# A change to a kernel

A Trainium2 kernel in raw Bass. Each change is traced through the code before it is run; then its result is given, and at the end why.

## The inputs

The reference program's inputs, by name, type and shape:

~~~text
L0_attn_x: float32 [4, 512, 128]
L0_attn_W_in: float32 [128, 512]
L0_attn_conv_w: float32 [256, 4]
L0_attn_conv_b: float32 [256]
L0_attn_W_x: float32 [256, 33]
L0_attn_dt_w: float32 [256]
L0_attn_dt_b: float32 [256]
L0_attn_A_log: float32 [256, 16]
L0_attn_D: float32 [256]
L0_attn_W_out: float32 [256, 128]
L0_ffn_Wp: float32 [128, 128]
L0_ffn_bp: float32 [128]
L0_ffn_We: float32 [8, 128, 128]
L0_ffn_be: float32 [8, 128]
L0_ffn_Vg: float32 [8, 128, 64]
L0_c: float32 [4, 128]
L0_wmod: float32 [128, 768]
~~~

## The kernel

This version passes the check below. Parts that the changes do not touch are left out, as marked.

~~~python
from contextlib import ExitStack
import numpy as np
import concourse.bass as bass
from concourse import mybir
ALU = mybir.AluOpType
ACT = mybir.ActivationFunctionType
AX = mybir.AxisListType.X
F32 = mybir.dt.float32
BF16 = mybir.dt.bfloat16
P = 128
NB = 4
T = 512
NT = T // P
DI = 256
NH = DI // P
NS = 16
KC = 4
NE = 8
RV = 64
NP3 = 3
NPART = NS * NP3 + NP3
C_AT = 64
EPS = 1e-5
SMALL = {"selE": NE, "conv_b": NH, "dt_w": NH, "dt_b": NH, "D": NH, "A_log": NH * NS, "conv_w": NH * KC, "low": 8, "sel": NS + 1, "tri": NE * NE}
EARLY = ["vec_ln1", "act_rstd1", "vec_xn1", "pe_xT", "act_hT"]
HEAD = EARLY + ["pe_x0", "pe_x1", "act_x0", "act_x1", "vec_c0", "act_t0", "vec_x0", "vec_c1", "act_t1", "vec_x1",
                "pe_ssm", "act_hi", "vec_u", "act_mid", "sp_c", "vec_parts", "pe_delta", "act_soft", "vec_soft",
                "soft_sum", "soft_add", "delta_x"]
LEAD = {"vec_ln1": -6, "act_rstd1": -5, "vec_xn1": -4, "pe_xT": -2, "act_hT": -2,
        "pe_x0": 0, "act_x0": 0, "vec_c0": 0.5, "pe_x1": 0.6, "act_x1": 0.6, "act_t0": 1, "vec_c1": 1, "pe_z0": 1,
        "vec_x0": 2, "act_t1": 2, "act_z0": 2, "vec_z0": 2, "vec_x1": 2, "pe_z1": 3, "act_z1": 3, "vec_z1": 3,
        "pe_ssm": 4, "act_hi": 4, "sp_c": 4, "vec_u": 5, "act_mid": 6, "vec_parts": 7, "pe_delta": 8, "act_soft": 8,
        "vec_soft": 9, "soft_sum": 9.5, "soft_add": 10, "delta_x": 11}
LAG = {"vec_y": 1, "pool_g": 2, "pe_wout": 5.4, "vec_x2": 5.6, "act_rstd2": 6.6, "vec_xn2": 7.4, "pe_xT2": 9, "act_h2T": 9,
       "pe_r0": 10, "act_r0": 10, "pe_r1": 11, "act_r1": 11, "pe_r2": 12, "act_r2": 12, "pe_r3": 13, "act_r3": 13,
       "vec_clamp": 14, "act_sqrt": 15, "vec_gate1": 16, "act_gexp": 17, "vec_gate2": 18, "pe_wT": 20, "act_wT": 20,
       "pe_o": 21}
for _e in range(NE):
    LAG |= {f"pe_b{_e}": 21 + _e, f"vec_h{_e}": 21 + _e}
    if _e >= 2:
        LAG[f"pe_a{_e - 2}"] = 21 + _e
LAG |= {f"pe_a{NE - 2}": 29, f"pe_a{NE - 1}": 30, "vec_out": 31, "pool_out": 31, "sp_out": 31}
FIT = [0.95, 0.75, 0.48]
SETUP = {"pe_z0": 0, "pe_z1": 0, "act_z0": 0, "vec_z0": 0, "act_z1": 0, "vec_z1": 0, "pe_gate0": 4, "pe_gate1": 4, "vec_gates": 5, "pool_wog": 6, "pe_V0": 8, "pe_V1": 8, "vec_V": 9}
def plan():
    steps = [[] for _ in range(NB * NS)]
    for name, n in SETUP.items():
        steps[n].append((name, 0))
    for q in range(NB - 1):
        fit = FIT[q]
        for name, n in LAG.items():
            steps[NS * (q + 1) + int(n * fit)].append((name, q))
    for q in range(1, NB):
        for name, n in LEAD.items():
            steps[max(NS * (q - 1) + int(n), 0)].append((name, q))
    order = [("modulate", 0)] + [(name, 0) for name in HEAD] + [("first", 0)]
    for s, pieces in enumerate(steps):
        order += [("scan", s), *pieces]
    return order + [("last", 0)] + [(name, NB - 1) for name in LAG]
C_AHEAD = 4
AHEAD = 3
BEHIND = 3
NG = 3
W9_AT = 32
def bank_plan(order, shared_banks):
    uses, turn = {}, []
    for name, q in order:
        if name in shared_banks:
            count, sem, per, first = shared_banks[name]
            for i in range(count):
                k = len(turn)
                before = turn[k - NG] if k >= NG else None
                uses.setdefault((name, q), []).append((k % NG, before))
                turn.append((sem, per * q + first + i))
    return uses
def adaln_mamba_experts(nc, x, W_in, smalls, W_x, W_out, We_Wp, be_bp, VgT, cT, wmod, eye, C_dram, out):
    order = plan()
    with ExitStack() as ctx:
        def sb(name, shape, dt=F32):
            return ctx.enter_context(nc.sbuf_tensor(name, shape, dt))
        def ps(name, shape):
            return ctx.enter_context(nc.psum_tensor(name, shape, F32))
        ND, NX, NHB, NPB, NC, NW = 4, 4, 4, 4, 5, 3
        def sem(name):
            return ctx.enter_context(nc.semaphore(name))
# ... lines 86 to 89 left out
        (c_in, wm_in, ident_in, small_in, win_in, wx_in, wo_in, v_in, w9_in, b9_in) = map(sem, (
            "c_in", "wm_in", "ident_in", "small_in", "win_in", "wx_in", "wo_in", "v_in", "w9_in",
            "b9_in"))
# ... lines 93 to 103 left out
            "xT_done", "hT_ready", "x_done", "z_done", "xin_ready", "tap_done", "conv_done",
            "xth_ready", "xconv_ready", "zth_ready", "zgate_ready"))
        (ssm_done, C_rows_ready, C_stored, hi_ready, rest_ready, mid_ready, parts_ready, delta_done,
         dabs_ready, softin_half, softin_ready, dexp_ready, dw1_ready, dcor_ready, dlog_ready,
         dsum_ready, delta_ready, dx_ready) = map(sem, (
            "ssm_done", "C_rows_ready", "C_stored", "hi_ready", "rest_ready", "mid_ready",
            "parts_ready", "delta_done", "dabs_ready", "softin_half", "softin_ready", "dexp_ready",
            "dw1_ready", "dcor_ready", "dlog_ready", "dsum_ready", "delta_ready", "dx_ready"))
        (Bps_ready, dA_half, dA_ready, dBx_ready, scan_done, prod_ready, nsum_done) = map(sem, (
            "Bps_ready", "dA_half", "dA_ready", "dBx_ready", "scan_done", "prod_ready",
            "nsum_done"))
        (y_ready, yg_ready, wout_done, x2_ready, xT2_done, h2T_ready) = map(sem, (
            "y_ready", "yg_ready", "wout_done", "x2_ready", "xT2_done", "h2T_ready"))
# ... lines 117 to 122 left out
            "gs_ready", "gr_ready", "rw_ready", "msk_ready", "keep_ready", "fw_ready", "sw_ready",
            "swz_ready", "rsw_ready", "w_ready", "w_hi_ready", "w_part0", "w_rest_ready",
            "w_mid_ready", "w_part1", "w_parts_ready", "wT_done", "wTp_ready", "wT_ready"))
        (o_start, b_done, wh_ready, a_done, acc_ready, out_ready, stored) = map(sem, (
            "o_start", "b_done", "wh_ready", "a_done", "acc_ready", "out_ready", "stored"))
        normT_done = [xT_done, xT2_done]
        shared_banks = {
            "pe_xT": (1, hT_ready, 1, 1), "pe_x0": (1, conv_done, 2, 1), "pe_x1": (1, conv_done, 2, 2),
            "pe_z0": (1, zgate_ready, 2, 1), "pe_z1": (1, zgate_ready, 2, 2), "pe_ssm": (1, rest_ready, 1, 1),
            "pe_delta": (1, softin_ready, 1, 1), "pe_wout": (1, x2_ready, 1, 1), "pe_xT2": (1, h2T_ready, 1, 1),
            "pe_wT": (1, wT_ready, 1, 1), **{f"pe_b{e}": (1, wh_ready, NE, e + 1) for e in range(NE)},
            "pe_gate0": (1, gates_read, 2, 1), "pe_gate1": (1, gates_read, 2, 2),
            "pe_V0": (1, M_ready, 2, 1), "pe_V1": (1, M_ready, 2, 2),
# ... lines 136 to 138 left out
        Win = sb("Win", [P, 2 * DI])
# ... lines 140 to 144 left out
        convb, dtw, dtb, Dsk = (part_of[k] for k in ("conv_b", "dt_w", "dt_b", "D"))
# ... lines 146 to 153 left out
        A = sb("A", [P, NH, NS])
        Wo = sb("Wo", [P, NH, P])
        Wog = sb("Wog", [P, NB, NH, P])
        W9 = sb("W9", [P, (NE + 1) * P])
        b9 = sb("b9", [W9_AT + NE + 1, P])
        V = sb("V", [RV, NE, P])
        M = sb("M", [P, NE, P])
        c_sb = sb("c_sb", [P, NB])
        c_th = sb("c_th", [P, NB])
# ... lines 163 to 166 left out
        mod1 = sb("mod1", [P, 4, NB])
# ... lines 168 to 174 left out
        lnv = sb("lnv", [P, 2, NT])
        rstd = sb("rstd", [P, 2, NT])
        xn = sb("xn", [P, 2, NT, P])
        hT = sb("hT", [P, T])
        h2T = sb("h2T", [P, NB, T])
        xch = sb("xch", [P, NH, T])
        th = sb("th", [P, NH, T])
        xconv = sb("xconv", [P, 2, NH, T])
# ... lines 183 to 186 left out
        dexp = sb("dexp", [P, NH, T])
        drel = sb("drel", [P, NH, T])
        dlog = sb("dlog", [P, NH, T])
        dw1 = sb("dw1", [P, NH, T])
        delta = sb("delta", [P, 2, NH, T])
        dx = sb("dx", [P, 2, NH, T])
# ... lines 193 to 225 left out
        wT9_all = sb("wT9_all", [P, T])
        wT9 = wT9_all[0:W9_AT + NE + 1, :]
        wh = sb("wh", [P, NW, T])
        graw = wT9_all
        acc = sb("acc", [P, NT, P])
        gsgn = acc[:, :, :].rearrange("p j o -> p (j o)")
        Bps = [ps(f"Bps{i}", [P, T]) for i in range(2)]
        Yps = ps("Yps", [P, NH, T])
        Ops = ps("Ops", [P, T])
        G = [ps(f"G{i}", [P, T]) for i in range(NG)]
# ... lines 236 to 248 left out
        def _(sp):
            for dst, src, landed in loads:
                sp.dma_start(dst, src).then_inc(landed, 16)
            def load_C(s):
                sp.wait_ge(C_stored, 16 * (s // NS + 1))
                if s >= NC:
                    sp.wait_ge(prod_ready, s - NC + 1)
                sp.dma_start(C_sb[:, s % NC], C_dram[s // NS, s % NS].partition_broadcast(P)
                             ).then_inc(C_in[s % NC], 16)
            for name, q in order:
                if name == "sp_c":
                    sp.wait_ge(C_rows_ready, q + 1)
                    sp.dma_start(C_dram[q], C_rows).then_inc(C_stored, 16)
                elif name == "first":
                    for s in range(C_AHEAD):
                        load_C(s)
                elif name == "scan":
                    if q + C_AHEAD <= last_s:
                        load_C(q + C_AHEAD)
                elif name == "sp_out":
                    sp.wait_ge(out_ready, q + 1)
                    sp.dma_start(out[q].rearrange("(j p) i -> p j i", p=P), x_sb[:, q]).then_inc(stored, 16)
            sp.wait_ge(stored, 16 * NB)
        def soft_sum(eng, q):
            eng.wait_ge(dcor_ready, q + 1)
            eng.wait_ge(dlog_ready, q + 1)
            eng.tensor_tensor(dlog[:, :, :], dlog[:, :, :], dw1[:, :, :], ALU.subtract).then_inc(dsum_ready, 1)
        def soft_add(eng, q):
            eng.wait_ge(dsum_ready, q + 1)
            eng.wait_ge(softin_ready, q + 1)
            if q >= 2:
                eng.wait_ge(dA_ready, NS * (q - 1))
            eng.tensor_tensor(delta[:, q % 2], dlog[:, :, :], drel[:, :, :], ALU.add).then_inc(delta_ready, 1)
        def delta_x(eng, q):
            eng.wait_ge(delta_ready, q + 1)
            eng.wait_ge(xconv_ready, 2 * (q + 1))
            if q >= 2:
                eng.wait_ge(dBx_ready, NS * (q - 1))
            eng.tensor_tensor(dx[:, q % 2], delta[:, q % 2], xconv[:, q % 2], ALU.mult).then_inc(dx_ready, 1)
        @block.gpsimd
        def _(pool):
            pool.memset(w41[:, :, :], 0.0).then_inc(w41_clear, 1)
            pool.wait_ge(w41_clear, 1)
            pool.memset(w41[:, :, W9_AT + NE:], 1.0).then_inc(w41_one, 1)
            for i in range(ND):
                pool.memset(dA[:, i, :, 0:1], 0.0).then_inc(reset_ready, 1)
            pool.wait_ge(small_in, 16)
            pool.tensor_copy(sel[:, :], selc).then_inc(sel_ready, 1)
            pool.tensor_copy(selE[:, :], part_of["selE"]).then_inc(sel_ready, 1)
            pool.wait_ge(wo_in, 16)
            pool.tensor_scalar(Wo[:, :, :], Wo[:, :, :], 0.5, 1.0, ALU.mult, ALU.mult).then_inc(Woh_ready, 1)
            for name, q in order:
                if name == "scan":
                    s = q
                    pool.wait_ge(scan_done, s + 1)
                    pool.wait_ge(C_in[s % NC], 16 * (s // NC + 1))
                    if s >= NPB:
                        pool.wait_ge(nsum_done, s - NPB + 1)
                    pool.tensor_tensor(prod[:, s % NPB], hs[:, s % NHB],
                                       C_sb[:, s % NC].unsqueeze(1).to_broadcast([P, NH, T]),
                                       ALU.mult).then_inc(prod_ready, 1)
                elif name == "pool_wog":
                    pool.wait_ge(gates_ready, 2)
                    pool.wait_ge(Woh_ready, 1)
                    for b in range(NB):
                        pool.tensor_tensor(Wog[:, b], Wo[:, :, :],
                                           gate[:, b, 0].unsqueeze(1).to_broadcast([P, NH, P]),
                                           ALU.mult).then_inc(Wog_ready, 1)
                elif name == "soft_sum" and q > 0:
                    soft_sum(pool, q)
                elif name == "soft_add" and q > 0:
                    soft_add(pool, q)
                elif name == "delta_x" and q > 0:
                    delta_x(pool, q)
                elif name == "pool_g":
                    pool.wait_ge(y_ready, 2 * (q + 1))
                    pool.wait_ge(zgate_ready, 2 * (q + 1))
                    if q > 0:
                        pool.wait_ge(wout_done, q)
                    pool.tensor_tensor(y2[:, :, :], y2[:, :, :], zz[:, q % 2], ALU.mult).then_inc(yg_ready, 1)
                elif name == "pool_out":
                    pool.wait_ge(acc_ready, q + 1)
                    pool.tensor_tensor(x_sb[:, q], acc[:, :, :], x_sb[:, q], ALU.add).then_inc(out_ready, 1)
        @block.scalar
        def _(act):
            act.preload_act_table_set("natural_log_exp_and_others")
            act.wait_ge(c_in, 16)
            act.activation(c_th[:, :], c_sb[:, :], ACT.Exp, scale=-1.0).then_inc(cth_ready, 1)
            act.wait_ge(small_in, 16)
            act.activation(convbh[:, :], convb[:, :], ACT.Copy, scale=0.5).then_inc(convbh_ready, 1)
            act.activation(Ae[:, :, :], Al[:, :, :], ACT.Exp).then_inc(Ae_ready, 1)
            def exps(s):
                q, n = divmod(s, NS)
                act.wait_ge(delta_ready, q + 1)
                act.wait_ge(A_ready, 1)
                act.wait_ge(reset_ready, ND)
                if s >= ND:
                    act.wait_ge(scan_done, s - ND + 1)
                for h in range(NH):
                    act.activation(dA[:, s % ND, h, 1:T], delta[:, q % 2, h, 1:T], ACT.Exp,
                                   scale=A[:, h, n:n + 1]).then_inc(dA_half if h == 0 else dA_ready, 1)
            def rstd_of(which, q):
                act.wait_ge(stats_ready[which], NT * (q + 1))
                if q > 0:
                    act.wait_ge(rstd_ready[which], q)
                act.activation(lnv[:, which], mv[:, which, :, 1], ACT.Ln, bias=low[:, 2:3]).then_inc(lnv_ready[which], 1)
                act.wait_ge(lnv_ready[which], q + 1)
                if q > 0:
                    act.wait_ge(xn_ready[which], NT * q)
                act.activation(rstd[:, which], lnv[:, which], ACT.Exp, scale=-0.5).then_inc(rstd_ready[which], 1)
            for name, q in order:
                g = banks.get(("pe_" + name[4:], q)) if name.startswith("act_") else None
# ... lines 361 to 366 left out
                elif name == "modulate":
                    act.wait_ge(mod_done, 1)
                    act.copy(mod[:, :, :], Yps[:, 0, 0:16].rearrange("p (k b) -> p k b", k=4)).then_inc(mod_ready, 1)
                    act.activation(mod1[:, :, :], Yps[:, 0, 0:16].rearrange("p (k b) -> p k b", k=4), ACT.Identity,
                                   bias=1.0).then_inc(mod_ready, 1)
                elif name == "act_rstd1":
                    rstd_of(0, q)
                elif name == "act_rstd2":
                    rstd_of(1, q)
                elif name == "act_hT":
                    g = banks[("pe_xT", q)]
                    act.wait_ge(xT_done, q + 1)
                    act.wait_ge(mod_ready, 2)
                    if q > 0:
                        act.wait_ge(x_done, 2 * q)
                        act.wait_ge(z_done, 2 * q)
                    act.activation(hT[:, :], G[g[0][0]][:, :], ACT.Identity, scale=mod1[:, 1, q:q + 1],
                                   bias=mod[:, 0, q:q + 1]).then_inc(hT_ready, 1)
                elif name == "act_h2T":
                    g = banks[("pe_xT2", q)]
                    act.wait_ge(xT2_done, q + 1)
                    act.activation(h2T[:, q], G[g[0][0]][:, :], ACT.Identity, scale=mod1[:, 3, q:q + 1],
                                   bias=mod[:, 2, q:q + 1]).then_inc(h2T_ready, 1)
                elif name in ("act_x0", "act_x1"):
                    h = int(name[-1])
                    k = 2 * q + h
                    act.wait_ge(x_done, k + 1)
                    act.wait_ge(taps_ready, 1)
                    act.wait_ge(convbh_ready, 1)
# ... lines 396 to 424 left out
                elif name == "act_mid":
                    act.wait_ge(rest_ready, q + 1)
                    if q > 0:
                        act.wait_ge(parts_ready, q)
                    act.copy(mid[0:NPART, :], rest).then_inc(mid_ready, 1)
                elif name == "act_soft":
                    g = G[banks[("pe_delta", q)][0][0]]
                    act.wait_ge(delta_done, q + 1)
                    if q > 0:
                        act.wait_ge(dcor_ready, q)
                    for h in range(NH):
                        act.activation(dexp[:, h], g[:, :], ACT.Abs, scale=dtw[:, h:h + 1],
                                       bias=dtb[:, h:h + 1]).then_inc(dabs_ready, 1)
                    if q > 0:
                        act.wait_ge(delta_ready, q)
                    for h in range(NH):
                        act.activation(drel[:, h], g[:, :], ACT.Relu, scale=dtw[:, h:h + 1], bias=dtb[:, h:h + 1]
                                       ).then_inc(softin_half if h == 0 else softin_ready, 1)
                    act.wait_ge(dabs_ready, 2 * (q + 1))
                    act.activation(dexp[:, :, :], dexp[:, :, :], ACT.Exp, scale=-1.0).then_inc(dexp_ready, 1)
                    act.wait_ge(dexp_ready, q + 1)
                    if q > 0:
                        act.wait_ge(delta_ready, q)
                    act.activation(dlog[:, :, :], dexp[:, :, :], ACT.Ln, bias=1.0).then_inc(dlog_ready, 1)
                elif name[:5] == "act_r":
                    j = int(name[-1])
                    for i in range(2):
# ... lines 452 to 455 left out
                        for e in range(4):
                            act.activation(G[g[i][0]][:, e * P:(e + 1) * P], G[g[i][0]][:, e * P:(e + 1) * P], ACT.Square,
                                           accum_out=r2[:, q, j, 4 * i + e:4 * i + e + 1]
                                           ).then_inc(sq_some if e < 3 else sq_done, 1)
                elif name == "act_sqrt":
                    act.wait_ge(clamp_ready, q + 1)
# ... lines 462 to 468 left out
                elif name == "act_gexp":
                    act.wait_ge(gd_ready, q + 1)
                    if q > 0:
                        act.wait_ge(rw_ready, q)
                    act.activation(ge[:, :, :], gd[:, :, :], ACT.Exp).then_inc(ge_ready, 1)
                elif name == "act_wT":
                    g = G[g[0][0]]
                    act.wait_ge(wT_done, q + 1)
                    if q > 0:
                        act.wait_ge(b_done, NE * q)
                        act.wait_ge(o_start, q)
                    act.copy(wTp[:, :], g[0:NP3 * NE, :]).then_inc(wTp_ready, 1)
                    act.copy(wT9[W9_AT:, :], g[W9_AT:W9_AT + NE + 1, :]).then_inc(wT_ready, 1)
        @block.vector
        def _(vec):
            vec.wait_ge(c_in, 16)
            vec.wait_ge(cth_ready, 1)
            vec.tensor_scalar(c_h[:, :], c_th[:, :], 1.0, None, ALU.add).then_inc(ch_ready, 1)
            vec.wait_ge(ch_ready, 1)
            vec.reciprocal(c_th[:, :], c_h[:, :]).then_inc(csig_ready, 1)
            vec.wait_ge(csig_ready, 1)
            vec.tensor_tensor(c_s[:, :], c_th[:, :], c_sb[:, :], ALU.mult).then_inc(cs_ready, 1)
            vec.wait_ge(small_in, 16)
            vec.tensor_scalar(taps[:, :, :], conv_w, 0.5, None, ALU.mult).then_inc(taps_ready, 1)
            vec.wait_ge(Ae_ready, 1)
            vec.tensor_scalar(A[:, :, :], Ae[:, :, :], -1.0, None, ALU.mult).then_inc(A_ready, 1)
            def dbx(s):
                q = s // NS
                vec.wait_ge(Bps_ready, s + 1)
                vec.wait_ge(dx_ready, q + 1)
                if s >= NX:
                    vec.wait_ge(scan_done, s - NX + 1)
                vec.tensor_tensor(dBx[:, s % NX], dx[:, q % 2], Bps[s % 2][:, :].unsqueeze(1).to_broadcast([P, NH, T]),
                                  ALU.mult).then_inc(dBx_ready, 1)
            def stats_of(which, q, src):
                if q > 0:
                    vec.wait_ge(bn_ready[which], NT * q)
                    vec.wait_ge(stats_ready[which], NT * q)
                for j in range(NT):
                    vec.bn_stats(stats[:, which, j], src[:, q, j]).then_inc(bn_ready[which], 1)
                if q > 0:
                    vec.wait_ge(rstd_ready[which], q)
                    vec.wait_ge(xn_ready[which], NT * q)
                for j in range(NT):
                    vec.wait_ge(bn_ready[which], NT * q + j + 1)
                    vec.bn_aggr(mv[:, which, j], stats[:, which, j]).then_inc(stats_ready[which], 1)
            def norm_of(which, q, src):
                vec.wait_ge(rstd_ready[which], q + 1)
                vec.wait_ge(stats_ready[which], NT * (q + 1))
                if q > 0:
                    vec.wait_ge(normT_done[which], q)
                for j in range(NT):
                    vec.tensor_scalar(xn[:, which, j], src[:, q, j], mv[:, which, j, 0:1], rstd[:, which, j:j + 1],
                                      ALU.subtract, ALU.mult).then_inc(xn_ready[which], 1)
            for name, q in order:
# ... lines 524 to 545 left out
                elif name in ("vec_c0", "vec_c1"):
# ... lines 547 to 550 left out
                    for i in range(1, KC):
                        if k > 0 or i > 1:
                            vec.wait_ge(tap_done, 2 * k + i - 1)
                        vec.scalar_tensor_tensor(xch[:, h, i:], g[:, :T - i], taps[:, h, KC - 1 - i:KC - i],
                                                 xch[:, h, i:], ALU.mult, ALU.add
                                                 ).then_inc(tap_done if i < KC - 1 else conv_done, 1)
                elif name in ("vec_x0", "vec_x1"):
                    h = int(name[-1])
                    k = 2 * q + h
                    vec.wait_ge(xth_ready, k + 1)
                    if q >= 2:
                        vec.wait_ge(y_ready, 2 * (q - 1))
                        vec.wait_ge(dx_ready, q - 1)
                    vec.scalar_tensor_tensor(xconv[:, q % 2, h], th[:, h], 1.0, xch[:, h], ALU.add,
                                             ALU.mult).then_inc(xconv_ready, 1)
                elif name in ("vec_z0", "vec_z1"):
                    h = int(name[-1])
# ... lines 568 to 574 left out
                elif name == "vec_u":
                    g = banks[("pe_ssm", q)]
                    vec.wait_ge(hi_ready, q + 1)
                    if q > 0:
                        vec.wait_ge(mid_ready, q)
                        vec.wait_ge(parts_ready, q)
                    vec.scalar_tensor_tensor(rest, hi[0:NPART, :], low[0:NPART, 0:1],
                                             G[g[0][0]][0:NPART, :], ALU.mult, ALU.add).then_inc(rest_ready, 1)
                elif name == "vec_parts":
                    vec.wait_ge(mid_ready, q + 1)
                    if q >= 2:
                        vec.wait_ge(Bps_ready, NS * (q - 1))
                        vec.wait_ge(delta_done, q - 1)
                    vec.scalar_tensor_tensor(parts[0:NPART, q % 2], mid[0:NPART, :], low[0:NPART, 1:2],
                                             rest, ALU.mult, ALU.add).then_inc(parts_ready, 1)
                elif name == "vec_soft":
                    vec.wait_ge(dexp_ready, q + 1)
                    if q > 0:
                        vec.wait_ge(dsum_ready, q)
                    vec.tensor_scalar(dw1[:, :, :], dexp[:, :, :], 1.0, None, ALU.add).then_inc(dw1_ready, 1)
                    vec.wait_ge(dw1_ready, q + 1)
                    vec.scalar_tensor_tensor(dw1[:, :, :].rearrange("p h t -> p (h t)"),
                                             dw1[:, :, :].rearrange("p h t -> p (h t)"), -1.0,
                                             dexp[:, :, :].rearrange("p h t -> p (h t)"), ALU.add, ALU.subtract
                                             ).then_inc(dcor_ready, 1)
                elif name == "soft_sum" and q == 0:
                    soft_sum(vec, q)
                elif name == "soft_add" and q == 0:
                    soft_add(vec, q)
                elif name == "delta_x" and q == 0:
                    delta_x(vec, q)
                elif name == "vec_gates":
                    for i in range(2):
                        b = banks[(f"pe_gate{i}", 0)][0][0]
# ... lines 609 to 612 left out
                        vec.wait_ge(gates_read, i + 1)
                        vec.tensor_scalar(gsgn, graw[:, :], 0.0, 2.0, ALU.is_ge, ALU.mult).then_inc(gsgn_twice, 1)
                        vec.wait_ge(gsgn_twice, i + 1)
                        vec.tensor_scalar(gsgn, gsgn, -1.0, None, ALU.add).then_inc(gsgn_ready, 1)
# ... lines 617 to 737 left out
        def _(pe):
            def shared(name, q, i=0):
                bank, before = banks[(name, q)][i]
                if before is not None:
                    pe.wait_ge(*before)
                return G[bank]
            def bcast_B(s):
                q, n = divmod(s, NS)
                pe.wait_ge(parts_ready, q + 1)
                pe.wait_ge(sel_ready, 2)
                if s >= 2:
                    pe.wait_ge(dBx_ready, s - 1)
                pe.matmul(Bps[s % 2][:, :], sel[0:NPART, n:n + 1].to_broadcast([NPART, P]), parts[0:NPART, q % 2], start=True, stop=True
                          ).then_inc(Bps_ready, 1)
            def nsum(s):
                q, n = divmod(s, NS)
                pe.wait_ge(prod_ready, s + 1)
                if n == 0:
                    pe.wait_ge(mod_ready, 2)
                    if q > 0:
                        pe.wait_ge(y_ready, 2 * q)
                for h in range(NH):
                    mm = pe.matmul(Yps[:, h], ident[:, :], prod[:, s % NPB, h], start=(n == 0), stop=(n == NS - 1))
                mm.then_inc(nsum_done, 1)
# ... lines 762 to 767 left out
            for name, q in order:
# ... lines 769 to 785 left out
                elif name == "pe_xT2":
                    g = shared(name, q)
                    pe.wait_ge(xn_ready[1], NT * (q + 1))
                    for j in range(NT):
                        mm = pe.transpose(g[:, j * P:(j + 1) * P], xn[:, 1, j], ident[:, :])
                    mm.then_inc(xT2_done, 1)
                elif name in ("pe_x0", "pe_x1"):
                    h = int(name[-1])
                    g = shared(name, q)
                    pe.wait_ge(hT_ready, q + 1)
                    pe.wait_ge(win_in, 16)
                    pe.matmul(g[:, :], Win[:, h * P:(h + 1) * P], hT[:, :], start=True, stop=True).then_inc(x_done, 1)
                elif name in ("pe_z0", "pe_z1"):
                    h = int(name[-1])
                    g = shared(name, q)
                    pe.matmul(g[:, :], Win[:, DI + h * P:DI + (h + 1) * P], hT[:, :], start=True, stop=True
                              ).then_inc(z_done, 1)
                elif name == "pe_ssm":
                    g = shared(name, q)
                    pe.wait_ge(wx_in, 16)
                    pe.wait_ge(xconv_ready, 2 * (q + 1))
                    for h in range(NH):
                        mm = pe.matmul(g[0:C_AT + NS, :], Wx[:, h], xconv[:, q % 2, h], start=(h == 0), stop=(h == NH - 1))
                    mm.then_inc(ssm_done, 1)
                elif name == "pe_delta":
                    g = shared(name, q)
# ... lines 812 to 848 left out
                elif name == "pe_wT":
# ... lines 850 to 853 left out
                    for j in range(NT):
                        mm = pe.transpose(g[0:W9_AT + NE + 1, j * P:(j + 1) * P], w41[:, j], ident[:, :])
                    mm.then_inc(wT_done, 1)
                elif name == "pe_o":
                    pe.wait_ge(w9_in, 16)
                    pe.wait_ge(b9_in, 16)
                    pe.wait_ge(wT_ready, q + 1)
                    pe.wait_ge(h2T_ready, q + 1)
                    if q > 0:
                        pe.wait_ge(acc_ready, q)
                    for j in range(NT):
                        pe.matmul(Ops[:, j * P:(j + 1) * P], h2T[:, q, j * P:(j + 1) * P], W9[:, NE * P:],
                                  start=(j == 0), stop=False, skip_group_check=True)
                        mm = pe.matmul(Ops[:, j * P:(j + 1) * P], wT9[W9_AT:, j * P:(j + 1) * P], b9[W9_AT:, :],
                                       start=False, stop=False, skip_group_check=True)
                    mm.then_inc(o_start, 1)
                elif name[:4] == "pe_b":
                    e = int(name[-1])
                    g = shared(name, q)
                    pe.wait_ge(wTp_ready, q + 1)
                    pe.matmul(g[:, :], selE[0:NP3 * NE, e:e + 1].to_broadcast([NP3 * NE, P]), wTp[:, :], start=True,
                              stop=True).then_inc(b_done, 1)
                elif name[:4] == "pe_a":
                    e = int(name[-1])
                    pe.wait_ge(wh_ready, NE * q + e + 1)
                    for j in range(NT):
                        mm = pe.matmul(Ops[:, j * P:(j + 1) * P], wh[:, (NE * q + e) % NW, j * P:(j + 1) * P], W9[:, e * P:(e + 1) * P],
                                       start=False, stop=(e == NE - 1), skip_group_check=True)
                    mm.then_inc(a_done, 1)
def kernel(L0_attn_x, L0_attn_W_in, L0_attn_conv_w, L0_attn_conv_b, L0_attn_W_x, L0_attn_dt_w, L0_attn_dt_b,
# ... lines 884 to 886 left out
    def halves(a):
        return a.reshape(NH, P).T
# ... lines 889 to 926 left out
    for name, a in arrays.items():
        a = np.ascontiguousarray(a)
        ins["in_" + name] = a
        args.append(nc.dram_tensor("in_" + name, a.shape, mybir.dt.from_np(a.dtype), kind="ExternalInput").ap())
    out = nc.dram_tensor("out", (NB, T, P), F32, kind="ExternalOutput").ap()
    C_dram = nc.dram_tensor("C_dram", (NB, NS, T), F32, kind="Internal").ap()
# ... lines 933 to 935 left out
~~~

## The check

Each version is built for the chip and then run in the instruction-level simulator with its race detector on. The run must end, and the outputs must be finite and agree with the reference within bounds. A version can fail by a data race, a semaphore race, a deadlock, NaN or inf, wrong values, a read of memory that it has not written, or a refusal by the build. The simulator fills memory that was never written with NaN and refuses most reads of bytes that still belong to an earlier tile.

## Change 1, to the kernel above

~~~diff
--- before.py
+++ after.py
@@ -23,25 +23,31 @@
 EPS = 1e-5
 SMALL = {"selE": NE, "conv_b": NH, "dt_w": NH, "dt_b": NH, "D": NH, "A_log": NH * NS, "conv_w": NH * KC, "low": 8, "sel": NS + 1, "tri": NE * NE}
 EARLY = ["vec_ln1", "act_rstd1", "vec_xn1", "pe_xT", "act_hT"]
-HEAD = EARLY + ["pe_x0", "pe_x1", "act_x0", "act_x1", "vec_c0", "act_t0", "vec_x0", "vec_c1", "act_t1", "vec_x1",
-                "pe_ssm", "act_hi", "vec_u", "act_mid", "sp_c", "vec_parts", "pe_delta", "act_soft", "vec_soft",
-                "soft_sum", "soft_add", "delta_x"]
+HEAD = [(name, 0) for name in EARLY] + [("vec_ln1", 1), ("pe_x0", 0), ("pe_x1", 0), ("act_rstd1", 1), ("vec_xn1", 1)] + [
+    (name, 0) for name in (
+        "act_x0", "vec_c0", "act_x1", "act_t0", "vec_x0", "vec_c1", "act_t1", "vec_x1",
+        "pe_z0", "pe_ssm", "pe_z1", "act_z0", "vec_z0", "act_z1", "vec_z1", "act_hi", "vec_u", "act_mid", "sp_c")] + [
+    ("pe_xT", 1), ("act_hT", 1)] + [
+    (name, 0) for name in (
+        "vec_parts", "pe_delta", "act_soft0", "act_soft1", "vec_soft0", "soft_sum0", "soft_add0", "delta_x0",
+        "vec_soft1", "soft_sum1", "soft_add1", "delta_x1")] + [("first", 0)]
 LEAD = {"vec_ln1": -6, "act_rstd1": -5, "vec_xn1": -4, "pe_xT": -2, "act_hT": -2,
         "pe_x0": 0, "act_x0": 0, "vec_c0": 0.5, "pe_x1": 0.6, "act_x1": 0.6, "act_t0": 1, "vec_c1": 1, "pe_z0": 1,
         "vec_x0": 2, "act_t1": 2, "act_z0": 2, "vec_z0": 2, "vec_x1": 2, "pe_z1": 3, "act_z1": 3, "vec_z1": 3,
-        "pe_ssm": 4, "act_hi": 4, "sp_c": 4, "vec_u": 5, "act_mid": 6, "vec_parts": 7, "pe_delta": 8, "act_soft": 8,
-        "vec_soft": 9, "soft_sum": 9.5, "soft_add": 10, "delta_x": 11}
+        "pe_ssm": 4, "act_hi": 4, "sp_c": 4, "vec_u": 5, "act_mid": 6, "vec_parts": 7, "pe_delta": 8, "act_soft0": 8,
+        "act_soft1": 8, "vec_soft0": 9, "vec_soft1": 9, "soft_sum0": 9.5, "soft_add0": 9.5, "soft_sum1": 10,
+        "soft_add1": 10, "delta_x0": 11, "delta_x1": 11}
 LAG = {"vec_y": 1, "pool_g": 2, "pe_wout": 5.4, "vec_x2": 5.6, "act_rstd2": 6.6, "vec_xn2": 7.4, "pe_xT2": 9, "act_h2T": 9,
        "pe_r0": 10, "act_r0": 10, "pe_r1": 11, "act_r1": 11, "pe_r2": 12, "act_r2": 12, "pe_r3": 13, "act_r3": 13,
-       "vec_clamp": 14, "act_sqrt": 15, "vec_gate1": 16, "act_gexp": 17, "vec_gate2": 18, "pe_wT": 20, "act_wT": 20,
-       "pe_o": 21}
+       "pe_o": 14, "vec_clamp": 14, "act_sqrt": 15, "vec_gate1": 16, "act_gexp": 17, "vec_gate2": 18, "pe_wT": 20,
+       "act_wT": 20, "pe_bias": 21}
 for _e in range(NE):
     LAG |= {f"pe_b{_e}": 21 + _e, f"vec_h{_e}": 21 + _e}
     if _e >= 2:
         LAG[f"pe_a{_e - 2}"] = 21 + _e
 LAG |= {f"pe_a{NE - 2}": 29, f"pe_a{NE - 1}": 30, "vec_out": 31, "pool_out": 31, "sp_out": 31}
 FIT = [0.95, 0.75, 0.48]
-SETUP = {"pe_z0": 0, "pe_z1": 0, "act_z0": 0, "vec_z0": 0, "act_z1": 0, "vec_z1": 0, "pe_gate0": 4, "pe_gate1": 4, "vec_gates": 5, "pool_wog": 6, "pe_V0": 8, "pe_V1": 8, "vec_V": 9}
+SETUP = {"pe_gate0": 0, "pe_gate1": 0, "vec_gates": 1, "pool_wog": 2, "pe_V0": 3, "pe_V1": 3, "vec_V": 4}
 def plan():
     steps = [[] for _ in range(NB * NS)]
     for name, n in SETUP.items():
@@ -52,8 +58,9 @@
             steps[NS * (q + 1) + int(n * fit)].append((name, q))
     for q in range(1, NB):
         for name, n in LEAD.items():
-            steps[max(NS * (q - 1) + int(n), 0)].append((name, q))
-    order = [("modulate", 0)] + [(name, 0) for name in HEAD] + [("first", 0)]
+            if (name, q) not in HEAD:
+                steps[NS * (q - 1) + int(n)].append((name, q))
+    order = [("modulate", 0)] + HEAD
     for s, pieces in enumerate(steps):
         order += [("scan", s), *pieces]
     return order + [("last", 0)] + [(name, NB - 1) for name in LAG]
@@ -104,10 +111,10 @@
             "xT_done", "hT_ready", "x_done", "z_done", "xin_ready", "tap_done", "conv_done",
             "xth_ready", "xconv_ready", "zth_ready", "zgate_ready"))
         (ssm_done, C_rows_ready, C_stored, hi_ready, rest_ready, mid_ready, parts_ready, delta_done,
-         dabs_ready, softin_half, softin_ready, dexp_ready, dw1_ready, dcor_ready, dlog_ready,
+         dabs_ready, softin_ready, dexp_ready, dw1_ready, dcor_ready, dlog_ready,
          dsum_ready, delta_ready, dx_ready) = map(sem, (
             "ssm_done", "C_rows_ready", "C_stored", "hi_ready", "rest_ready", "mid_ready",
-            "parts_ready", "delta_done", "dabs_ready", "softin_half", "softin_ready", "dexp_ready",
+            "parts_ready", "delta_done", "dabs_ready", "softin_ready", "dexp_ready",
             "dw1_ready", "dcor_ready", "dlog_ready", "dsum_ready", "delta_ready", "dx_ready"))
         (Bps_ready, dA_half, dA_ready, dBx_ready, scan_done, prod_ready, nsum_done) = map(sem, (
             "Bps_ready", "dA_half", "dA_ready", "dBx_ready", "scan_done", "prod_ready",
@@ -123,13 +130,13 @@
             "gs_ready", "gr_ready", "rw_ready", "msk_ready", "keep_ready", "fw_ready", "sw_ready",
             "swz_ready", "rsw_ready", "w_ready", "w_hi_ready", "w_part0", "w_rest_ready",
             "w_mid_ready", "w_part1", "w_parts_ready", "wT_done", "wTp_ready", "wT_ready"))
-        (o_start, b_done, wh_ready, a_done, acc_ready, out_ready, stored) = map(sem, (
-            "o_start", "b_done", "wh_ready", "a_done", "acc_ready", "out_ready", "stored"))
+        (bias_done, b_done, wh_ready, a_done, acc_ready, out_ready, stored) = map(sem, (
+            "bias_done", "b_done", "wh_ready", "a_done", "acc_ready", "out_ready", "stored"))
         normT_done = [xT_done, xT2_done]
         shared_banks = {
             "pe_xT": (1, hT_ready, 1, 1), "pe_x0": (1, conv_done, 2, 1), "pe_x1": (1, conv_done, 2, 2),
             "pe_z0": (1, zgate_ready, 2, 1), "pe_z1": (1, zgate_ready, 2, 2), "pe_ssm": (1, rest_ready, 1, 1),
-            "pe_delta": (1, softin_ready, 1, 1), "pe_wout": (1, x2_ready, 1, 1), "pe_xT2": (1, h2T_ready, 1, 1),
+            "pe_delta": (1, softin_ready, 2, 2), "pe_wout": (1, x2_ready, 1, 1), "pe_xT2": (1, h2T_ready, 1, 1),
             "pe_wT": (1, wT_ready, 1, 1), **{f"pe_b{e}": (1, wh_ready, NE, e + 1) for e in range(NE)},
             "pe_gate0": (1, gates_read, 2, 1), "pe_gate1": (1, gates_read, 2, 2),
             "pe_V0": (1, M_ready, 2, 1), "pe_V1": (1, M_ready, 2, 2),
@@ -156,7 +163,6 @@
         Wog = sb("Wog", [P, NB, NH, P])
         W9 = sb("W9", [P, (NE + 1) * P])
         b9 = sb("b9", [W9_AT + NE + 1, P])
-        V = sb("V", [RV, NE, P])
         M = sb("M", [P, NE, P])
         c_sb = sb("c_sb", [P, NB])
         c_th = sb("c_th", [P, NB])
@@ -175,7 +181,7 @@
         lnv = sb("lnv", [P, 2, NT])
         rstd = sb("rstd", [P, 2, NT])
         xn = sb("xn", [P, 2, NT, P])
-        hT = sb("hT", [P, T])
+        hT = sb("hT", [P, 2, T])
         h2T = sb("h2T", [P, NB, T])
         xch = sb("xch", [P, NH, T])
         th = sb("th", [P, NH, T])
@@ -226,6 +232,7 @@
         wT9_all = sb("wT9_all", [P, T])
         wT9 = wT9_all[0:W9_AT + NE + 1, :]
         wh = sb("wh", [P, NW, T])
+        V = wh[0:RV, 0:NE * P // T].rearrange("r w (e i) -> r (w e) i", i=P)
         graw = wT9_all
         acc = sb("acc", [P, NT, P])
         gsgn = acc[:, :, :].rearrange("p j o -> p (j o)")
@@ -269,22 +276,25 @@
                     sp.wait_ge(out_ready, q + 1)
                     sp.dma_start(out[q].rearrange("(j p) i -> p j i", p=P), x_sb[:, q]).then_inc(stored, 16)
             sp.wait_ge(stored, 16 * NB)
-        def soft_sum(eng, q):
-            eng.wait_ge(dcor_ready, q + 1)
-            eng.wait_ge(dlog_ready, q + 1)
-            eng.tensor_tensor(dlog[:, :, :], dlog[:, :, :], dw1[:, :, :], ALU.subtract).then_inc(dsum_ready, 1)
-        def soft_add(eng, q):
-            eng.wait_ge(dsum_ready, q + 1)
-            eng.wait_ge(softin_ready, q + 1)
+        def soft_sum(eng, q, h):
+            k = NH * q + h
+            eng.wait_ge(dcor_ready, k + 1)
+            eng.wait_ge(dlog_ready, k + 1)
+            eng.tensor_tensor(dlog[:, h], dlog[:, h], dw1[:, h], ALU.subtract).then_inc(dsum_ready, 1)
+        def soft_add(eng, q, h):
+            k = NH * q + h
+            eng.wait_ge(dsum_ready, k + 1)
+            eng.wait_ge(softin_ready, k + 1)
             if q >= 2:
                 eng.wait_ge(dA_ready, NS * (q - 1))
-            eng.tensor_tensor(delta[:, q % 2], dlog[:, :, :], drel[:, :, :], ALU.add).then_inc(delta_ready, 1)
-        def delta_x(eng, q):
-            eng.wait_ge(delta_ready, q + 1)
-            eng.wait_ge(xconv_ready, 2 * (q + 1))
+            eng.tensor_tensor(delta[:, q % 2, h], dlog[:, h], drel[:, h], ALU.add).then_inc(delta_ready, 1)
+        def delta_x(eng, q, h):
+            k = NH * q + h
+            eng.wait_ge(delta_ready, k + 1)
+            eng.wait_ge(xconv_ready, k + 1)
             if q >= 2:
                 eng.wait_ge(dBx_ready, NS * (q - 1))
-            eng.tensor_tensor(dx[:, q % 2], delta[:, q % 2], xconv[:, q % 2], ALU.mult).then_inc(dx_ready, 1)
+            eng.tensor_tensor(dx[:, q % 2, h], delta[:, q % 2, h], xconv[:, q % 2, h], ALU.mult).then_inc(dx_ready, 1)
         @block.gpsimd
         def _(pool):
             pool.memset(w41[:, :, :], 0.0).then_inc(w41_clear, 1)
@@ -314,12 +324,12 @@
                         pool.tensor_tensor(Wog[:, b], Wo[:, :, :],
                                            gate[:, b, 0].unsqueeze(1).to_broadcast([P, NH, P]),
                                            ALU.mult).then_inc(Wog_ready, 1)
-                elif name == "soft_sum" and q > 0:
-                    soft_sum(pool, q)
-                elif name == "soft_add" and q > 0:
-                    soft_add(pool, q)
-                elif name == "delta_x" and q > 0:
-                    delta_x(pool, q)
+                elif name[:-1] == "soft_sum" and q > 0:
+                    soft_sum(pool, q, int(name[-1]))
+                elif name[:-1] == "soft_add" and q > 0:
+                    soft_add(pool, q, int(name[-1]))
+                elif name[:-1] == "delta_x" and q > 0:
+                    delta_x(pool, q, int(name[-1]))
                 elif name == "pool_g":
                     pool.wait_ge(y_ready, 2 * (q + 1))
                     pool.wait_ge(zgate_ready, 2 * (q + 1))
@@ -339,12 +349,12 @@
             act.activation(Ae[:, :, :], Al[:, :, :], ACT.Exp).then_inc(Ae_ready, 1)
             def exps(s):
                 q, n = divmod(s, NS)
-                act.wait_ge(delta_ready, q + 1)
                 act.wait_ge(A_ready, 1)
                 act.wait_ge(reset_ready, ND)
                 if s >= ND:
                     act.wait_ge(scan_done, s - ND + 1)
                 for h in range(NH):
+                    act.wait_ge(delta_ready, NH * q + h + 1)
                     act.activation(dA[:, s % ND, h, 1:T], delta[:, q % 2, h, 1:T], ACT.Exp,
                                    scale=A[:, h, n:n + 1]).then_inc(dA_half if h == 0 else dA_ready, 1)
             def rstd_of(which, q):
@@ -377,10 +387,10 @@
                     g = banks[("pe_xT", q)]
                     act.wait_ge(xT_done, q + 1)
                     act.wait_ge(mod_ready, 2)
-                    if q > 0:
-                        act.wait_ge(x_done, 2 * q)
-                        act.wait_ge(z_done, 2 * q)
-                    act.activation(hT[:, :], G[g[0][0]][:, :], ACT.Identity, scale=mod1[:, 1, q:q + 1],
+                    if q >= 2:
+                        act.wait_ge(x_done, 2 * (q - 1))
+                        act.wait_ge(z_done, 2 * (q - 1))
+                    act.activation(hT[:, q % 2], G[g[0][0]][:, :], ACT.Identity, scale=mod1[:, 1, q:q + 1],
                                    bias=mod[:, 0, q:q + 1]).then_inc(hT_ready, 1)
                 elif name == "act_h2T":
                     g = banks[("pe_xT2", q)]
@@ -427,25 +437,23 @@
                     if q > 0:
                         act.wait_ge(parts_ready, q)
                     act.copy(mid[0:NPART, :], rest).then_inc(mid_ready, 1)
-                elif name == "act_soft":
+                elif name in ("act_soft0", "act_soft1"):
+                    h = int(name[-1])
+                    k = NH * q + h
                     g = G[banks[("pe_delta", q)][0][0]]
                     act.wait_ge(delta_done, q + 1)
                     if q > 0:
-                        act.wait_ge(dcor_ready, q)
-                    for h in range(NH):
-                        act.activation(dexp[:, h], g[:, :], ACT.Abs, scale=dtw[:, h:h + 1],
-                                       bias=dtb[:, h:h + 1]).then_inc(dabs_ready, 1)
-                    if q > 0:
-                        act.wait_ge(delta_ready, q)
-                    for h in range(NH):
-                        act.activation(drel[:, h], g[:, :], ACT.Relu, scale=dtw[:, h:h + 1], bias=dtb[:, h:h + 1]
-                                       ).then_inc(softin_half if h == 0 else softin_ready, 1)
-                    act.wait_ge(dabs_ready, 2 * (q + 1))
-                    act.activation(dexp[:, :, :], dexp[:, :, :], ACT.Exp, scale=-1.0).then_inc(dexp_ready, 1)
-                    act.wait_ge(dexp_ready, q + 1)
-                    if q > 0:
-                        act.wait_ge(delta_ready, q)
-                    act.activation(dlog[:, :, :], dexp[:, :, :], ACT.Ln, bias=1.0).then_inc(dlog_ready, 1)
+                        act.wait_ge(dcor_ready, k + 1 - NH)
+                    act.activation(dexp[:, h], g[:, :], ACT.Abs, scale=dtw[:, h:h + 1],
+                                   bias=dtb[:, h:h + 1]).then_inc(dabs_ready, 1)
+                    act.wait_ge(dabs_ready, k + 1)
+                    act.activation(dexp[:, h], dexp[:, h], ACT.Exp, scale=-1.0).then_inc(dexp_ready, 1)
+                    if q > 0:
+                        act.wait_ge(delta_ready, k + 1 - NH)
+                    act.activation(drel[:, h], g[:, :], ACT.Relu, scale=dtw[:, h:h + 1], bias=dtb[:, h:h + 1]
+                                   ).then_inc(softin_ready, 1)
+                    act.wait_ge(dexp_ready, k + 1)
+                    act.activation(dlog[:, h], dexp[:, h], ACT.Ln, bias=1.0).then_inc(dlog_ready, 1)
                 elif name[:5] == "act_r":
                     j = int(name[-1])
                     for i in range(2):
@@ -476,7 +484,7 @@
                     act.wait_ge(wT_done, q + 1)
                     if q > 0:
                         act.wait_ge(b_done, NE * q)
-                        act.wait_ge(o_start, q)
+                        act.wait_ge(bias_done, q)
                     act.copy(wTp[:, :], g[0:NP3 * NE, :]).then_inc(wTp_ready, 1)
                     act.copy(wT9[W9_AT:, :], g[W9_AT:W9_AT + NE + 1, :]).then_inc(wT_ready, 1)
         @block.vector
@@ -495,7 +503,7 @@
             def dbx(s):
                 q = s // NS
                 vec.wait_ge(Bps_ready, s + 1)
-                vec.wait_ge(dx_ready, q + 1)
+                vec.wait_ge(dx_ready, NH * (q + 1))
                 if s >= NX:
                     vec.wait_ge(scan_done, s - NX + 1)
                 vec.tensor_tensor(dBx[:, s % NX], dx[:, q % 2], Bps[s % 2][:, :].unsqueeze(1).to_broadcast([P, NH, T]),
@@ -560,7 +568,7 @@
                     vec.wait_ge(xth_ready, k + 1)
                     if q >= 2:
                         vec.wait_ge(y_ready, 2 * (q - 1))
-                        vec.wait_ge(dx_ready, q - 1)
+                        vec.wait_ge(dx_ready, NH * (q - 1))
                     vec.scalar_tensor_tensor(xconv[:, q % 2, h], th[:, h], 1.0, xch[:, h], ALU.add,
                                              ALU.mult).then_inc(xconv_ready, 1)
                 elif name in ("vec_z0", "vec_z1"):
@@ -587,22 +595,22 @@
                         vec.wait_ge(delta_done, q - 1)
                     vec.scalar_tensor_tensor(parts[0:NPART, q % 2], mid[0:NPART, :], low[0:NPART, 1:2],
                                              rest, ALU.mult, ALU.add).then_inc(parts_ready, 1)
-                elif name == "vec_soft":
-                    vec.wait_ge(dexp_ready, q + 1)
-                    if q > 0:
-                        vec.wait_ge(dsum_ready, q)
-                    vec.tensor_scalar(dw1[:, :, :], dexp[:, :, :], 1.0, None, ALU.add).then_inc(dw1_ready, 1)
-                    vec.wait_ge(dw1_ready, q + 1)
-                    vec.scalar_tensor_tensor(dw1[:, :, :].rearrange("p h t -> p (h t)"),
-                                             dw1[:, :, :].rearrange("p h t -> p (h t)"), -1.0,
-                                             dexp[:, :, :].rearrange("p h t -> p (h t)"), ALU.add, ALU.subtract
+                elif name in ("vec_soft0", "vec_soft1"):
+                    h = int(name[-1])
+                    k = NH * q + h
+                    vec.wait_ge(dexp_ready, k + 1)
+                    if q > 0:
+                        vec.wait_ge(dsum_ready, k + 1 - NH)
+                    vec.tensor_scalar(dw1[:, h], dexp[:, h], 1.0, None, ALU.add).then_inc(dw1_ready, 1)
+                    vec.wait_ge(dw1_ready, k + 1)
+                    vec.scalar_tensor_tensor(dw1[:, h], dw1[:, h], -1.0, dexp[:, h], ALU.add, ALU.subtract
                                              ).then_inc(dcor_ready, 1)
-                elif name == "soft_sum" and q == 0:
-                    soft_sum(vec, q)
-                elif name == "soft_add" and q == 0:
-                    soft_add(vec, q)
-                elif name == "delta_x" and q == 0:
-                    delta_x(vec, q)
+                elif name[:-1] == "soft_sum" and q == 0:
+                    soft_sum(vec, q, int(name[-1]))
+                elif name[:-1] == "soft_add" and q == 0:
+                    soft_add(vec, q, int(name[-1]))
+                elif name[:-1] == "delta_x" and q == 0:
+                    delta_x(vec, q, int(name[-1]))
                 elif name == "vec_gates":
                     for i in range(2):
                         b = banks[(f"pe_gate{i}", 0)][0][0]
@@ -794,11 +802,11 @@
                     g = shared(name, q)
                     pe.wait_ge(hT_ready, q + 1)
                     pe.wait_ge(win_in, 16)
-                    pe.matmul(g[:, :], Win[:, h * P:(h + 1) * P], hT[:, :], start=True, stop=True).then_inc(x_done, 1)
+                    pe.matmul(g[:, :], Win[:, h * P:(h + 1) * P], hT[:, q % 2], start=True, stop=True).then_inc(x_done, 1)
                 elif name in ("pe_z0", "pe_z1"):
                     h = int(name[-1])
                     g = shared(name, q)
-                    pe.matmul(g[:, :], Win[:, DI + h * P:DI + (h + 1) * P], hT[:, :], start=True, stop=True
+                    pe.matmul(g[:, :], Win[:, DI + h * P:DI + (h + 1) * P], hT[:, q % 2], start=True, stop=True
                               ).then_inc(z_done, 1)
                 elif name == "pe_ssm":
                     g = shared(name, q)
@@ -856,17 +864,19 @@
                     mm.then_inc(wT_done, 1)
                 elif name == "pe_o":
                     pe.wait_ge(w9_in, 16)
-                    pe.wait_ge(b9_in, 16)
-                    pe.wait_ge(wT_ready, q + 1)
                     pe.wait_ge(h2T_ready, q + 1)
                     if q > 0:
                         pe.wait_ge(acc_ready, q)
                     for j in range(NT):
                         pe.matmul(Ops[:, j * P:(j + 1) * P], h2T[:, q, j * P:(j + 1) * P], W9[:, NE * P:],
                                   start=(j == 0), stop=False, skip_group_check=True)
+                elif name == "pe_bias":
+                    pe.wait_ge(b9_in, 16)
+                    pe.wait_ge(wT_ready, q + 1)
+                    for j in range(NT):
                         mm = pe.matmul(Ops[:, j * P:(j + 1) * P], wT9[W9_AT:, j * P:(j + 1) * P], b9[W9_AT:, :],
                                        start=False, stop=False, skip_group_check=True)
-                    mm.then_inc(o_start, 1)
+                    mm.then_inc(bias_done, 1)
                 elif name[:4] == "pe_b":
                     e = int(name[-1])
                     g = shared(name, q)
~~~

### Trace

**Step 1. Hunks in order.**
- `HEAD` becomes (name, q) pairs. It gains the z pieces of q = 0 and the first five pieces of q = 1.
- `LEAD` splits the soft pieces by h. `LAG` moves `pe_o` from 21 to 14 and adds `pe_bias` at 21. `SETUP` moves gates and V to steps 0–4.
- `plan` skips pieces already in `HEAD`.
- `softin_half` is dropped, `o_start` becomes `bias_done`, and the `pe_delta` release becomes `(1, softin_ready, 2, 2)`.
- `V` becomes a view of `wh`. `hT` gets two slots.
- `soft_sum`, `soft_add`, `delta_x`, `act_soft` and `vec_soft` work per half, with counts `k = NH * q + h`.
- `exps`, `dbx` and the `vec_x` waits are rescaled. `act_hT`, `pe_x` and `pe_z` use `q % 2`.
- `act_wT` waits `bias_done`. The old `pe_o` loop is split into `pe_o` and `pe_bias`.

**Step 2. Head order and banks.** Does any shared bank wait point forward?
- The uses are xT(0) k0, x0 k1, x1 k2, z0 k3, ssm k4, z1 k5, xT(1) k6, delta k7.
- z0 waits `hT_ready` 1. ssm waits `conv_done` 1 and z1 waits `conv_done` 2. xT(1) waits `zgate_ready` 1, from `vec_z0`, which is listed earlier. delta waits `rest_ready` 1, from `vec_u`, also earlier. These are in order.
- Step 0 then has gate0 k8 (`zgate_ready` 2), gate1 k9 (`hT_ready` 2), pe_x0(1) k10 (`softin_ready` 2) and pe_x1(1) k11, which waits `gates_read` 1.
- `vec_gates` stands in step 1, after `("scan", 1)`. So the tensor engine may stop in step 0 until the vector engine has gone through scan 1. Whether vector scan 1 needs a `bcast_B` that PE issues in its own scan 1 is in left-out lines. This stays open.

**Step 3. Early layer norm of q = 1.**
- `stats_of(0, 1)` waits `bn_ready` 4, `stats_ready` 4, `rstd_ready` 1 and `xn_ready` 4, all produced by q = 0 pieces in `EARLY`.
- `norm_of` waits `xT_done` 1, and pe_xT(0) precedes it on PE. Nothing here points forward.

**Step 4. Two slots of `hT`.**
- For q = 2 `act_hT` waits `x_done` 2 and `z_done` 2, which are exactly the readers of q = 0 in slot 0. For q = 3 it waits 4 and 4, covering q = 1 in slot 1.
- For q = 1 slot 1 has no earlier reader.
- `pe_z` has no `hT_ready` wait, but `pe_x` of the same q precedes it on PE with `pe.wait_ge(hT_ready, q + 1)`.

**Step 5. Soft pieces per half.**
- For q = 0 `softin_ready` reaches 1 after Relu h0 and 2 after Relu h1. The bank release at 2q + 2 is right: 2, 4, 6, 8. Abs h1 reads the same bank, and its completion is required by `act.wait_ge(dabs_ready, k + 1)` ahead of Relu h1.
- `dexp` h for q = 1 is rewritten after `dcor_ready` k − 1, which is 1 for k = 2 and 2 for k = 3. `drel` and `dlog` are rewritten after `delta_ready` k − 1, the matching add.
- `dsum_ready` is raised by vector at q = 0 and by pool later. Pool at k = 2 waits `dcor_ready` 3. That increment comes from vector after `vec.wait_ge(dsum_ready, 1)` and after both q = 0 sums on its strict FIFO queue, so the increments do not mix.
- `delta` for q = 2 waits `dA_ready` 16. The h = 1 activation raises it once per scan, so the scale is unchanged. `dx_ready` is now 2 per q; `dbx` waits 2(q + 1) and `vec_x` waits 2(q − 1).

**Step 6. `V` in `wh`.**
- `NE * P // T` is 2, so V covers `wh[0:64, 0:2]`, 1024 floats per partition, reshaped to 8 × 128. The count matches and the rows are contiguous.
- Could `vec_h` of q = 0 overwrite V too soon? Those pieces stand at step 16 + int(21·0.95) = 35 and later, against pe_V at step 3. pe_b follows pe_V on PE, where the Trainium skill's tensor engine page says matmuls complete in program order. The `vec_h` waits are left out, but its input is the pe_b bank.

**Step 7. Where does the moved `pe_o` fall?** LAG of q goes to step `NS * (q + 1) + int(n * fit)`.
- q = 0, fit 0.95: `pe_a6` is at 16 + int(27.55) = 43, `pe_a7` at 16 + int(28.5) = 44, `vec_out` at 16 + int(29.45) = 45.
- q = 1, fit 0.75: `pe_o` is at 32 + int(10.5) = 42. Before the change it was at 32 + int(15.75) = 47, behind 45.
- So the PE stream holds pe_o(1) ahead of pe_a6(0) and pe_a7(0).

**Step 8. What does pe_o(1) wait for?**
- Its lines are `if q > 0: pe.wait_ge(acc_ready, q)`, so it needs `acc_ready` at 1.
- `pool_out` of q = 0 waits the same value 1 before it adds `acc` into `x_sb`, so value 1 stands for the finished accumulator of q = 0. The vec_out lines are left out. The finished `Ops` of q = 0 needs pe_a7(0), whose matmul carries `stop=(e == NE - 1)` and whose completion raises `a_done` to 8.
- pe_a6(0) and pe_a7(0) sit behind the blocked wait on PE's own queue. The wait stops that queue, and the reordering the tensor engine has is only for weight loads.
- The cycle is PE at pe_o(1) → `acc_ready` 1 → vec_out(0) → `a_done` 8 → pe_a7(0) → behind pe_o(1) on PE.
- Could `acc_ready` 1 come from something earlier? `Ops` is a single bank. If the wait did pass at step 42, `start=(j == 0)` would reset the bank's written bits while two experts of q = 0 were still outstanding, so even that reading does not give a correct run.

**Step 9. Remaining places.**
- pe_o(2) is at 48 + int(6.72) = 54. pe_a7(1) is at 32 + int(22.5) = 54 but is appended first. vec_out(1) is at 55, so PE stops one step early there; the outcome depends on left-out scan lines.
- pe_o(3) is in the tail after `last`, and vec_out(2) is at 48 + int(14.88) = 62, earlier.
- pe_o(0) has no `acc_ready` wait. `bias_done` counts one per q, as `o_start` did.

**Step 10. Weighing.** The half-wise counts, the `hT` slots and the V view hold. Step 2 leaves a possible stall at step 0, resting on left-out lines. The wait of pe_o(1) at step 42 on an accumulator that PE itself finishes at step 44 is independent of timing. The forecast is a hang, with PE, vector and then the other engines waiting for ever.

Verdict before the run: it deadlocks (chance of passing: 4 in 100).

### Result

The version deadlocked.

~~~text
DeadlockException: Deadlock detected!
simulate(): machine quiescent with 5 timeline(s) still parked — deadlock:
  Core 0: DVE waits for PE, PE waits for DVE.
  Core 0: DVE is stuck at I-1708 (EventSemaphore, just before kernel.py:509): Bps_ready (Sem181) is 4 and must be >= 5. PE I-2895 (Matmult, kernel.py:758) would add 1, but comes 3 instructions after I-2890, where PE is stuck; 59 more instructions would add to it.
  Core 0: PE is stuck at I-2890 (EventSemaphore, just before kernel.py:805): gates_read (Sem147) is 0 and must be >= 1. DVE I-1714 (TensorCopy, kernel.py:620) would add 1, but comes 4 instructions after I-1708, where DVE is stuck; 1 more instruction would add to it.
  Core 0: PL is stuck at I-288 (EventSemaphore, just before kernel.py:317): scan_done (Sem185) is 1 and must be >= 2. DVE I-1712 (TensorScalarPtr, kernel.py:543) would add 1, but comes 3 instructions after I-1708, where DVE is stuck; 62 more instructions would add to it.
  Core 0: ACT is stuck at I-724 (EventSemaphore, just before kernel.py:408): x_done (Sem155) is 3 and must be >= 4. PE I-2891 (Matmult, kernel.py:805) would add 1, but comes 1 instruction after I-2890, where PE is stuck; 4 more instructions would add to it.
  Core 0: SP is stuck at I-83 (DMACopy, kernel.py:263): prod_ready (Sem186) is 1 and must be >= 2. PL I-289 (TensorTensor, kernel.py:317) would add 1, but comes 1 instruction after I-288, where PL is stuck; 62 more instructions would add to it.
~~~

## Trying a fix

Step 2's open question is answered. PE's `pe_x1` for q = 1 waits `gates_read` 1 in step 0, while `vec_gates` follows scan 1. DVE stops in that scan at `Bps_ready` 5, the value of `dbx(4)`; PE's broadcast comes after its stop. The line at fault is `SETUP`, with gates at 0 and `vec_gates` at 1. A repair must put `vec_gates` ahead of scan 1, as moving its entry to 0 does. The same slip stands in `LAG` (steps 7 to 9): `pe_o` 14 gives q = 1 step 42, before `pe_a7` of q = 0 at 44 and `vec_out` at 45, and q = 2 step 54, before `vec_out` of q = 1 at 55. Entry 18 gives 45 and 56, still before `pe_wT`; 17 gives 44.

~~~diff
--- before.py
+++ after.py
@@ -40,5 +40,5 @@
 LAG = {"vec_y": 1, "pool_g": 2, "pe_wout": 5.4, "vec_x2": 5.6, "act_rstd2": 6.6, "vec_xn2": 7.4, "pe_xT2": 9, "act_h2T": 9,
        "pe_r0": 10, "act_r0": 10, "pe_r1": 11, "act_r1": 11, "pe_r2": 12, "act_r2": 12, "pe_r3": 13, "act_r3": 13,
-       "pe_o": 14, "vec_clamp": 14, "act_sqrt": 15, "vec_gate1": 16, "act_gexp": 17, "vec_gate2": 18, "pe_wT": 20,
+       "pe_o": 18, "vec_clamp": 14, "act_sqrt": 15, "vec_gate1": 16, "act_gexp": 17, "vec_gate2": 18, "pe_wT": 20,
        "act_wT": 20, "pe_bias": 21}
 for _e in range(NE):
@@ -48,5 +48,5 @@
 LAG |= {f"pe_a{NE - 2}": 29, f"pe_a{NE - 1}": 30, "vec_out": 31, "pool_out": 31, "sp_out": 31}
 FIT = [0.95, 0.75, 0.48]
-SETUP = {"pe_gate0": 0, "pe_gate1": 0, "vec_gates": 1, "pool_wog": 2, "pe_V0": 3, "pe_V1": 3, "vec_V": 4}
+SETUP = {"pe_gate0": 0, "pe_gate1": 0, "vec_gates": 0, "pool_wog": 2, "pe_V0": 3, "pe_V1": 3, "vec_V": 4}
 def plan():
     steps = [[] for _ in range(NB * NS)]
~~~

Both gate matmuls precede `pe_x0` and `pe_x1` of q = 1 on PE, and their bank waits are met by head pieces, so `vec_gates` can finish in step 0. In step 45 `vec_out` of q = 0 needs only matmuls that PE issued before `pe_o` of q = 1. The risk is a wait in the left-out lines of `vec_gates` or `vec_out`, or a race that the stall at step 0 hid. A pass is the likelier outcome. Chance of passing: 80 in 100.

The patched version passed the check.

The pass confirms that the two entries together end the hang; a chip was not used. The `SETUP` entry cures the stall that the message shows. The `pe_o` entry was not tested alone, and no run reached the cycle it is meant for. It gives up part of the earlier start of `pe_o`: steps 45 and 56 for q = 1 and 2 in place of 42 and 54. Moving both gate matmuls later, behind `pe_x1` of q = 1 in the turns, would be another place to mend the first, so the sentence that a repair must put `vec_gates` ahead of scan 1 was too strict.

## Why change 1 failed

The rule comes from the code's bank plan and the message: an in-order queue must not wait on work that needs that queue's later instructions. With `before = turn[k - NG]`, turn 11 waits for turn 8, so the piece that releases turn 8 has to come, in its own engine's queue, before anything that needs work which PE issues after turn 11's wait.

The first kernel had `pe_gate0` and `pe_gate1` in step 4 and `vec_gates` in step 5. There the gates took turns 12 and 13, only `pe_ssm` took a turn (14) between them and `vec_gates`, and the first turn to wait for `gates_read`, turn 15 (`pe_V0`), came at step 8. The waits are real semaphore waits, so a chip would hang too (not run).

The trace in hindsight. Right outcome, but ranked on another cause. Step 2 had the real stall but left it open because the scan lines are left out, and step 10 put it second. Steps 7 and 8 decided the forecast on pe_o(1) at step 42 ahead of pe_a7(0) at 44; those numbers recount correctly, but the run never got there, so that cycle is not run. The patched version lacks it: `"pe_o": 18` gives 32 + int(13.5) = 45, where `vec_out` of q = 0 is appended first, and moves pe_o(2) from 54 to 56, after `vec_out` of q = 1 at 55.

To carry over. When producers and consumers move between steps of a rotating bank plan, list each turn's wait on turn k − NG and check that its releasing piece comes before any step in which that engine needs later work of the waiting one, counting scan work issued ahead.
